# A change to a kernel

A Trainium2 kernel in raw Bass. Each change is traced through the code before it is run; then its result is given, and at the end why.

## The reference

~~~python
import numpy as np
import jax
import jax.numpy as jnp
def _softmax(x, axis=-1):
    return jax.nn.softmax(x, axis=axis)
def _gelu(x):
    return jax.nn.gelu(x, approximate=True)
def _silu(x):
    return jax.nn.silu(x)
def _sigmoid(x):
    return jax.nn.sigmoid(x)
def _layernorm(x, axis=-1, eps=1e-05):
    m = jnp.mean(x, axis=axis, keepdims=True)
    v = jnp.var(x, axis=axis, keepdims=True)
    return (x - m) / jnp.sqrt(v + eps)
def _scatter_add(tgt, idx, src, axis=0):
    return tgt.at[idx].add(src)
def _segment_sum(src, seg, n):
    return jax.ops.segment_sum(src, seg, n)
kernel_name = 'mk_adj_ffn_d1_adj_r2_445327'
def setup_inputs(seed: int=0):
    np.random.seed(seed)
    _w = jnp.asarray
    def _rec_inputs():
        import jax
        import jax.numpy as jnp
        _gk = jax.random.key(seed)
        x = -0.0002928 + 1 * jax.random.normal(jax.random.fold_in(_gk, 1), (4096, 256), jnp.float32)
        _a = jax.random.bernoulli(jax.random.fold_in(_gk, 2), 0.00390625, (4096, 4096))
        _a = jnp.logical_or(_a, jnp.swapaxes(_a, -1, -2))
        _a = jnp.logical_or(_a, jnp.eye(4096, dtype=bool))
        adj = _a.astype(jnp.int32)
        return (x, adj)
    x, adj = _rec_inputs()
    def _L0_gnn_setup():
        import jax, jax.numpy as jnp
        import numpy as np
        N, D_IN, D_OUT = (4096, 256, 256)
        key = jax.random.key(seed)
        ks = jax.random.split(key, 8)
        scale_in = 1.0 / np.sqrt(D_IN)
        scale_cat = 1.0 / np.sqrt(2 * D_OUT)
        return {'x': jax.random.normal(ks[0], (N, D_IN), dtype=jnp.float32), 'adj': jax.random.randint(ks[1], (N, N), 0, 2, dtype=jnp.int32), 'W_self': jax.random.uniform(ks[2], (D_IN, D_OUT), jnp.float32, -scale_in, scale_in), 'b_self': jax.random.uniform(ks[3], (D_OUT,), jnp.float32, -scale_in, scale_in), 'W_nb': jax.random.uniform(ks[4], (D_IN, D_OUT), jnp.float32, -scale_in, scale_in), 'b_nb': jax.random.uniform(ks[5], (D_OUT,), jnp.float32, -scale_in, scale_in), 'W_comb': jax.random.uniform(ks[6], (2 * D_OUT, D_OUT), jnp.float32, -scale_cat, scale_cat), 'b_comb': jax.random.uniform(ks[7], (D_OUT,), jnp.float32, -scale_cat, scale_cat)}
    _L0_gnn_all = _L0_gnn_setup()
    _L0_gnn_in = {k: v for k, v in _L0_gnn_all.items() if k in ('W_self', 'b_self', 'W_nb', 'b_nb', 'W_comb', 'b_comb')}
    del _L0_gnn_all
    def _L0_ffn_setup():
        import jax, jax.numpy as jnp
        import numpy as np
        B, T, D = (4, 1024, 256)
        E, H, K = (8, 256, 2)
        key = jax.random.key(seed)
        ks = jax.random.split(key, 8)
        s_in = 1.0 / np.sqrt(D)
        s_h = 1.0 / np.sqrt(H)
        return {'x': jax.random.normal(ks[0], (B, T, D), dtype=jnp.float32), 'Wg': jax.random.uniform(ks[1], (D, E), jnp.float32, -s_in, s_in), 'bg': jax.random.uniform(ks[2], (E,), jnp.float32, -s_in, s_in), 'W1': jax.random.uniform(ks[3], (E, D, H), jnp.float32, -s_in, s_in), 'b1': jax.random.uniform(ks[4], (E, H), jnp.float32, -s_in, s_in), 'W2': jax.random.uniform(ks[5], (E, H, H), jnp.float32, -s_h, s_h), 'b2': jax.random.uniform(ks[6], (E, H), jnp.float32, -s_h, s_h)}
    _L0_ffn_all = _L0_ffn_setup()
    _L0_ffn_in = {k: v for k, v in _L0_ffn_all.items() if k in ('Wg', 'bg', 'W1', 'b1', 'W2', 'b2')}
    del _L0_ffn_all
    return {'x': x, 'adj': adj, 'L0_gnn_W_self': _L0_gnn_in['W_self'], 'L0_gnn_b_self': _L0_gnn_in['b_self'], 'L0_gnn_W_nb': _L0_gnn_in['W_nb'], 'L0_gnn_b_nb': _L0_gnn_in['b_nb'], 'L0_gnn_W_comb': _L0_gnn_in['W_comb'], 'L0_gnn_b_comb': _L0_gnn_in['b_comb'], 'L0_ffn_Wg': _L0_ffn_in['Wg'], 'L0_ffn_bg': _L0_ffn_in['bg'], 'L0_ffn_W1': _L0_ffn_in['W1'], 'L0_ffn_b1': _L0_ffn_in['b1'], 'L0_ffn_W2': _L0_ffn_in['W2'], 'L0_ffn_b2': _L0_ffn_in['b2']}
def reference(x, adj, L0_gnn_W_self, L0_gnn_b_self, L0_gnn_W_nb, L0_gnn_b_nb, L0_gnn_W_comb, L0_gnn_b_comb, L0_ffn_Wg, L0_ffn_bg, L0_ffn_W1, L0_ffn_b1, L0_ffn_W2, L0_ffn_b2):
    import jax
    import jax.numpy as jnp
    def _L0_gnn_ref(x, adj, W_self, b_self, W_nb, b_nb, W_comb, b_comb):
        import jax, jax.numpy as jnp
        import numpy as np
        N, D_IN, D_OUT = (4096, 256, 256)
        mask = (adj > 0).astype(x.dtype)
        deg = jnp.sum(mask, axis=1, keepdims=True)
        agg = mask @ x / jnp.maximum(deg, 1.0)
        self_f = x @ W_self + b_self
        nb_f = agg @ W_nb + b_nb
        combined = jnp.concatenate([self_f, nb_f], axis=-1)
        out = combined @ W_comb + b_comb
        return jax.nn.relu(out)
    def _L0_ffn_ref(x, Wg, bg, W1, b1, W2, b2):
        import jax, jax.numpy as jnp
        import numpy as np
        B, T, D = (4, 1024, 256)
        E, H, K = (8, 256, 2)
        Bx, Tx, Dx = x.shape
        xf = x.reshape(-1, Dx)
        logits = xf @ Wg + bg
        topk_scores, topk_idx = jax.lax.top_k(logits, K)
        topk_w = jax.nn.softmax(topk_scores, axis=-1)
        h = jax.nn.gelu(jnp.einsum('nd,edh->neh', xf, W1) + b1, approximate=False)
        y = jnp.einsum('neh,ehf->nef', h, W2) + b2
        sel = jnp.take_along_axis(y, topk_idx[:, :, None], axis=1)
        out = jnp.sum(topk_w[:, :, None] * sel, axis=1)
        return out.reshape(Bx, Tx, -1)
    x = x + _L0_gnn_ref(_layernorm(x, axis=-1), adj, L0_gnn_W_self, L0_gnn_b_self, L0_gnn_W_nb, L0_gnn_b_nb, L0_gnn_W_comb, L0_gnn_b_comb)
    x = x + _L0_ffn_ref(_layernorm(x, axis=-1)[None], L0_ffn_Wg, L0_ffn_bg, L0_ffn_W1, L0_ffn_b1, L0_ffn_W2, L0_ffn_b2)[0]
    return x
_drawn_inputs = setup_inputs
def setup_inputs(seed=0):
    import zlib
    import numpy as np
    out = dict(_drawn_inputs(seed))
    spreads = {}
    factors = {'L0_gnn_b_self': 4.018, 'L0_gnn_b_nb': 3.623, 'L0_ffn_b1': 6.471}
    for name, (base, spread) in spreads.items():
        noise = np.random.default_rng([zlib.crc32(name.encode()), seed]).standard_normal(out[name].shape)
        drawn = base * np.exp(spread * noise) if base else spread * noise
        out[name] = jnp.asarray(drawn.astype(out[name].dtype))
    for name, factor in factors.items():
        out[name] = (out[name] * factor).astype(out[name].dtype)
    return out
~~~

## The kernel

This version passes the check below. Parts that the changes do not touch are left out, as marked.

~~~python
from contextlib import ExitStack
import concourse.bass as bass
from concourse import mybir
ALU = mybir.AluOpType
ACT = mybir.ActivationFunctionType
AX = mybir.AxisListType
F32 = mybir.dt.float32
F16 = mybir.dt.float16
F8 = mybir.dt.float8e4
BF16 = mybir.dt.bfloat16
I32 = mybir.dt.int32
U32 = mybir.dt.uint32
P = 128
Q = 32
G = P // Q
EPS = 1e-5
XS = 2.0 ** 11
def gnn_moe_kernel(nc, x, adj, W_self, b_self, W_nb, b_nb, W_comb, b_comb, Wg, bg, W1, b1, W2, b2, out):
    N, D = x.shape
    E, _, H = W1.shape
    NT = N // P
    B = 4
    NG = NT // B
    KT = D // P
    NQ = N // G
    TT = 2 * P
    CAP = N // 2 + TT
    EH = (N + E * (TT - 1)) // TT
    ET = 2 * EH
    DUM = EH - N // TT
    PART = E * CAP + DUM * TT
    RW = 2 * D + 4
    assert D == H == 2 * P and N % (G * P) == 0 and E == 8 and B == 4
    xs_dram = nc.dram_tensor("dispatched", (2 * PART, RW), F16, kind="Internal").ap()
    yp_dram = nc.dram_tensor("pair_out", (2 * N, D), F32, kind="Internal").ap()
    x_v = x.rearrange("(g k c e) d -> g k c (e d)", g=G, k=NG, c=Q, e=B)
    out_v = out.rearrange("(g k c e) d -> g k c (e d)", g=G, k=NG, c=Q, e=B)
    adj_q = adj.rearrange("n (g j) -> (n g) j", g=G)
    adj_v = adj.rearrange("(b k r e) (g j) -> k e g r b j", b=G, k=NG, r=Q, e=B, g=G)
    yp_v = yp_dram[0:2 * N, :].rearrange("(k p e) d -> k p (e d)", k=NG, p=P, e=2 * B)
    with ExitStack() as ctx:
        def sb(name, shape, dt):
            return ctx.enter_context(nc.sbuf_tensor(name, shape, dt))
        def sem(name):
            return ctx.enter_context(nc.semaphore(name))
        bank = [ctx.enter_context(nc.psum_tensor(f"bank{i}", [P, 512], F32)) for i in range(8)]
# ... lines 47 to 56 left out
        emr, fms = bank[7][:, 2 * B * E:2 * B * E + 3], bank[6][:, 0:3]
        x_sb = sb("x_sb", [P, NT, D], F32)
        rows = sb("rows", [P, NT * RW], F16)
        row16 = rows[:, :].rearrange("p (t d) -> p t d", t=NT)
# ... lines 61 to 133 left out
        NQT = N // 2 // TT
# ... lines 135 to 145 left out
        def cut_setup(n):
            cuts[0] += n
            assert cuts[0] <= 2 * E * KT * H
            return setup_mem[:, cuts[0] - n:cuts[0]]
# ... lines 150 to 159 left out
        def cut(n):
            cuts[1] += n
            assert cuts[1] <= 8 * NQ
            return ring[:, cuts[1] - n:cuts[1]]
        R = 4
# ... lines 165 to 168 left out
        exT = cut(2 * TT * KT).bitcast(F16).rearrange("p (a q n) -> p a (q n)", a=2, q=4)
        ysb = rows_f[:, 0:2 * R, 0:D].rearrange("p (a s) n -> p a s n", s=2)
        yin = [m.bitcast(F32).rearrange("p (a e k n) -> p a e k n", a=2, e=B, k=2)[:, a] for m in
               (z_lo[:, :, :].rearrange("p t n -> p (t n)"), maskT[:, :, :].rearrange("p a n -> p (a n)")) for a in range(2)]
        Y = len(yin)
# ... lines 174 to 189 left out
        s_agh, s_agl, s_atp, s_aev, s_zp = (sem(n) for n in (
            "agg_hi", "agg_lo", "agg_and_self_transposed", "agg_and_self_copied", "combined_product"))
        s_adj = [sem(f"adj_loaded{i}") for i in range(4)]
        s_mD, s_mA, s_T, s_mm = sem("mask_by_vector"), sem("mask_by_scalar"), sem("mask_transposed"), sem("neighbours_summed")
        s_dg, s_ts, s_x1, s_s2, s_ve2, s_rs2 = (sem(n) for n in (
            "degree_chain", "acc_read", "x1_made", "stats2_chain", "variance2", "rstd2"))
        s_xh2, s_hi2, s_lo2, s_tp2, s_xT2, s_lgp = (sem(n) for n in (
            "normalised2", "hi2", "lo2", "transposed2", "transposed2_copied", "logits_product"))
        s_lg = sem("logits")
        s_rc, s_both, s_sl, s_rkp, s_slot = (sem(n) for n in ("route_chain", "one_hots", "slot_chain", "ranks", "slots"))
        s_sc = [sem("first_half_dispatched"), sem("second_half_dispatched")]
        s_ew, s_emx, s_emr, s_ech, s_es, s_eh, s_el = (sem(n) for n in (
            "expert_weights_loaded", "expert_max", "expert_max_sums", "expert_chain", "expert_scales",
            "expert_hi", "expert_lo"))
        s_tch, s_tab, s_dum = (sem(n) for n in ("table_chain", "tables", "dummies_written"))
        s_padw = [sem("first_pads_written"), sem("second_pads_written")]
        s_wd, s_wx, s_wc, s_wm = sem("logit_gap"), sem("gap_exp"), sem("mix_chain"), sem("mix_weights")
        s_er = [sem(f"expert_rows_loaded{i}") for i in range(R)]
        s_etp, s_idc, s_exT, s_ehp, s_eg, s_ehi, s_elo, s_eyp, s_ey = (sem(n) for n in (
            "e_transposed", "e_numbers_copied", "e_transposed_copied", "e_hidden_product", "e_hidden", "e_hidden_hi", "e_hidden_lo",
            "e_out_product", "e_out"))
        s_ysc = [sem(f"outputs_scattered{i}") for i in range(R)]
        s_yl, s_o1, s_o2, s_out = [sem(f"pairs_loaded{i}") for i in range(Y)], sem("first_added"), sem("second_added"), sem("out_written")
        s_ps, s_pa = sem("outputs_scaled"), sem("added_by_pool")
        class Chain:
            def __init__(self, eng, s, base):
                self.eng, self.s, self.base, self.n = eng, s, base, 0
            def __call__(self, ins):
                self.n += 1
                ins.then_inc(self.s, 1)
                self.eng.wait_ge(self.s, self.base + self.n)
        def flat(a, t):
            return a[:, at(t), :].rearrange("p o n -> p (o n)")
        def spread(a, n=B):
            return a[:, :].rearrange("p (o e) -> p o e", o=1).to_broadcast((P, n, E))
        def at(t, n=1):
            return slice(t, t + n) if isinstance(t, int) else bass.ds(t, n)
        def div(t, u, known, lag, n):
            return (known - lag) // n if known is not None else (unroll[0] // n) * kreg[0] + (u - lag) // n
        kreg, unroll = [None], [B]
        AGG, EVAC, X1, NORM, LOGIT, SCORE, HOT, SLOT = 3, 4, 5, 6, 7, 8, 11, 13
        PA, PZ, PT, PL, PR = 1, 2, 4, 5, 10
        EMAX, ESCALE, ESPLIT, PM = 2, 3, 4, 1
        GATE_STEPS = NT + SLOT - B + 1
        def steps(eng, step, peel, end, total=None, tail=0):
            total = NT if total is None else total
            run(eng, step, ((peel, total // B - tail),), end)
        def run(eng, step, loops, end, n=B, done=0):
            for a, b in loops:
                for t in range(done, n * a):
                    step(t, t, t)
                with eng.Fori(a, b) as k:
                    kreg[0], unroll[0] = k, n
                    for e in range(n):
                        step(n * k + e, e, None)
                done = n * b
            for t in range(done, end):
                step(t, t, t)
        LAST_RANKS, EARLY_PE, EARLY_DVE = NT + PR - B, 2, 1
        TAB1 = 7
        def live(known, lag, total=None):
            total = NT if total is None else total
            return known is None or 0 <= known - lag < total
        def write_pad(eng, h, e):
            row = eng.value_load(padrow[0:1, h, e:e + 1], min_val=0, max_val=2 * PART - TT)
            eng.dma_start(xs_dram[bass.ds(row, TT), :].rearrange("(p s) n -> p s n", s=2),
                          pad[:, :, :].to_broadcast((P, 2, RW))).then_inc(s_padw[h], 16)
        HI_DVE, LO_DVE = 24, 24
        def z_row(t):
            return z_hi[:, at(t), 0:D].rearrange("p o d -> p (o d)")
        def hi_made(eng, t):
            if t < HI_DVE:
                eng.wait_ge(s_hiA, t + 1)
            else:
                eng.wait_ge(s_hiD, t - HI_DVE + 1)
        def lo_made(eng, t):
            if t < LO_DVE:
                eng.wait_ge(s_loP, t + 1)
            else:
                eng.wait_ge(s_loD, t - LO_DVE + 1)
        def load_experts(eng, held, lags, t, u, known):
            kept = {j: r for j, r in held.get("tiles", {}).items() if u > 0}
            held["tiles"] = {}
            for lag in lags:
                if live(known, lag, ET):
                    held[lag] = kept.get(u - lag)
                    if held[lag] is None:
                        held[lag] = eng.value_load(tab[0:1, 1, at(t - lag)], min_val=0, max_val=E - 1)
                    kept[u - lag] = held[lag]
            held["tiles"] = {j: r for j, r in kept.items() if j > u - max(lags)}
        XCUT = (0, 1, 2, 4, 6, NG)
        def load_x(eng, i, quadrants):
            a, b = XCUT[i:i + 2]
            for g in quadrants:
                eng.dma_start(x_sb[Q * g:Q * g + Q, B * a:B * b, :].rearrange("p (k e) d -> p k (e d)", e=B),
                              x_v[g, a:b].rearrange("k c n -> c k n")).then_inc(s_x[i], 16)
        def apart(eng):
            eng.nop(nofuse=True)
        block = ctx.enter_context(nc.Block())
        @block.sync
        def _(sp):
            for i in range(len(XCUT) - 1):
                load_x(sp, i, (0, 1))
            def load_adj(t):
                s = 2 * (t % 2)
                if t >= 2:
                    sp.wait_ge(s_mD, t - 1)
                for g in range(G):
                    sp.dma_start(stage[Q * g:Q * g + Q, s], adj_v[t // B, t % B, g, :, 0:2, :]).then_inc(s_adj[s], 16)
            def load_expert(k):
                if k:
                    sp.wait_ge(s_el, 2 * k)
                for w, m in enumerate((W1, W2)):
                    sp.dma_start(wst[:, w], m[k].rearrange("(t p) n -> p t n", p=P)).then_inc(s_ew, 16)
            def write_dummy(i):
                q = i // DUM * PART + E * CAP + i % DUM * TT
                sp.dma_start(xs_dram[q:q + TT, :].rearrange("(p s) n -> p s n", s=2),
                             pad[:, :, :].to_broadcast((P, 2, RW))).then_inc(s_dum, 16)
# ... lines 308 to 327 left out
            def part_written(h):
                sp.wait_ge(s_padw[h], 16 * E)
                sp.wait_ge(s_sc[h], 16 * NT)
            def load_rows(t, u, known):
# ... lines 332 to 335 left out
                a = u % R
                if known is None or known >= R:
                    sp.wait_ge(s_etp, t - R + 1)
                    sp.wait_ge(s_idc, t - R + 1)
                    apart(sp)
                row = sp.value_load(tab[0:1, 0, at(t)], min_val=0, max_val=2 * PART - TT)
                sp.dma_start(erow[:, a], xs_dram[bass.ds(row, TT), :].rearrange("(p s) n -> p s n", s=2)).then_inc(s_er[a], 16)
                if known == R - 1:
                    sp.wait_ge(s_mm, NT)
# ... lines 345 to 352 left out
            PADS = range(7, 7 + E)
            PAIRS = range(EH + 7, EH + 7 + 2 * Y, 2)
            def load_pairs(k):
                first = k < NG // 2
                if k in (0, NG // 2):
                    for a in range(R):
                        sp.wait_ge(s_ysc[a], 32 * -(-((EH if first else ET) - a) // R))
                if not first:
                    sp.wait_ge(s_o2, B * (k - Y + 1))
                sp.dma_start(yin[k % Y].rearrange("p e k n -> p (e k n)"), yp_v[k]).then_inc(s_yl[k % Y], 16)
            run(sp, load_rows, ((4, 5), (6, 7)), ET)
            for k in range(NG // 2, NG):
                load_pairs(k)
            for k in range(NG // 2, NG):
                sp.wait_ge(s_o2, NT // 2 + (B - 1) * (k - NG // 2 + 1))
                sp.wait_ge(s_pa, 2 * (k - NG // 2 + 1))
                for g in range(G):
                    sp.dma_start(out_v[g, k], x_sb[Q * g:Q * g + Q, B * k:B * k + B, :].rearrange("p e d -> p (e d)")).then_inc(s_out, 16)
            sp.wait_ge(s_out, 16 * G * NG)
        @block.gpsimd
        def _(pool):
# ... lines 374 to 393 left out
            def rstd(k):
                pool.wait_ge(s_ve, k + 1)
                gp.tensor_tensor(rs[:, at(B * k, B)], ve[:, at(B * k, B)], mhalf[:, :], ALU.pow).then_inc(s_rs, 1)
                pool.wait_ge(s_rs, k + 1)
                gp.tensor_tensor(nbx[:, at(B * k, B)], mean[:, at(B * k, B)], rs[:, at(B * k, B)], ALU.mult).then_inc(s_nb, 1)
            def gather(t):
                s = 2 * (t % 2) + 1
                if t >= 2:
                    pool.wait_ge(s_mA, t - 1)
                for b in (2, 3):
                    gp.indirect_dma_start(
                        out=stage[:, s, b - 2, :], out_offset=None, in_=adj_q[:, :],
                        in_offset=bass.IndirectOffsetOnAxis(ap=gidx[:, 0:1], axis=0),
                        element_offset=(b * NQ + t // B * P + t % B) * N).then_inc(s_adj[s], 16)
            def dispatch(t):
                pool.wait_ge(s_lo2, t + 1)
                pool.wait_ge(s_hi2, t + 1)
                pool.wait_ge(s_slot, t // B + 1)
                for c in range(2):
                    gp.indirect_dma_start(
                        out=xs_dram[:, :], out_offset=bass.IndirectOffsetOnAxis(ap=slot[:, t, c:c + 1], axis=0),
                        in_=rows_f[:, t, :].bitcast(F16), in_offset=None).then_inc(s_sc[t // (NT // 2)], 16)
            def lo(t):
                hi_made(pool, t)
                apart(pool)
                gp.tensor_tensor(flat(z_lo, t), xh[:, t % 4, :], z_row(t), ALU.subtract).then_inc(s_loP, 1)
            rstd(0)
            rstd(1)
            for t in range(LO_DVE):
                if t % B == 0 and t // B + 2 < NG:
                    rstd(t // B + 2)
                lo(t)
                if t in (5, 13):
                    gather(t // 8)
            pool.dma_start(b1c[:, :, :], b1.rearrange("e (t p) -> p e t", p=P), allow_slow_non_contiguous=True).then_inc(s_b12, 16)
            pool.wait_ge(s_pad, 2)
            sent = 0
            for s in range(GATE_STEPS + 1):
                if 0 <= s - X1 < NT:
                    t = s - X1
                    pool.wait_ge(s_ve2, t + 1)
                    gp.tensor_tensor(rs[:, t:t + 1], ve[:, t:t + 1], mhalf[:, 0:1], ALU.pow).then_inc(s_rs2, 1)
                if s + 2 < NT:
                    gather(s + 2)
                for _ in range(1 if s < NT - 2 else 2):
                    if sent < B * ((s - SLOT) // B + 1):
                        dispatch(sent)
                        sent += 1
            def scatter(t, u, known):
                a = u % R
                pool.wait_ge(s_idc, t + 1)
                pool.wait_ge(s_ey, t + 1)
                apart(pool)
                for s in range(2):
                    gp.indirect_dma_start(
                        out=yp_dram[:, :], out_offset=bass.IndirectOffsetOnAxis(ap=enum[:, a, s:s + 1], axis=0),
                        in_=ysb[:, a, s, :], in_offset=None, bounds_check=2 * N - 1, oob_is_err=False).then_inc(s_ysc[a], 16)
            steps(pool, scatter, 1, ET, ET)
            for k in range(NG // 2, NG):
                for c in range(2):
                    pool.wait_ge(s_ps, 2 * (k - NG // 2) + c + 1)
                    if c:
                        pool.wait_ge(s_pa, 2 * (k - NG // 2) + 1)
                    gp.tensor_tensor(x_sb[:, B * k + B - 1, :], x_sb[:, B * k + B - 1, :], yin[k % Y][:, B - 1, c, :], ALU.add).then_inc(s_pa, 1)
        @block.scalar
        def _(act):
            sc = nc.scalar
            for i in range(len(XCUT) - 1):
                load_x(act, i, (2, 3))
            for w, m in enumerate((W_self, W_nb)):
                act.dma_start(wraw[:, w], m.rearrange("(t p) n -> p t n", p=P)).then_inc(s_w, 16)
            act.dma_start(wraw[:, 2:4].rearrange("p w t n -> p (w t) n"),
                          W_comb.rearrange("(t p) n -> p t n", p=P)).then_inc(s_w, 16)
            act.wait_ge(s_cst, 1)
            sc.activation(unused[:, :], m100[:, :], ACT.Sigmoid)
            def masks(t, u, known):
                s = 2 * (u % 2) + 1
                act.wait_ge(s_adj[s], 32 * (div(t, u, known, 0, 2) + 1))
                if known is None or known >= 2:
                    act.wait_ge(s_T, t - 1)
                apart(act)
                sc.activation(mask[:, u % 2, 2:4, :], stage[:, s], ACT.Sigmoid, bias=m100[:, 0:1], scale=200.0,
                              saturate=False).then_inc(s_mA, 1)
            for t in range(NT):
                if t >= 4:
                    lo_made(act, t - 4)
                if t % B == 0:
                    act.wait_ge(s_nb, t // B + 1)
                sc.activation(xh[:, t % 4, :], flat(x_sb, t), ACT.Identity, bias=nbx[:, at(t)],
                              scale=rs[:, at(t)]).then_inc(s_xh, 1)
                if 0 < t <= HI_DVE:
                    act.wait_ge(s_xh, t)
                    sc.copy(z_row(t - 1), xh[:, (t - 1) % 4, :]).then_inc(s_hiA, 1)
            masks(0, 0, 0)
            for w in range(2):
                act.wait_ge(s_wtp, w + 1)
                sc.copy(wT[:, w].rearrange("p t n -> p (t n)"), wps[w][:, :]).then_inc(s_wtc, 1)
            masks(1, 1, 1)
            act.wait_ge(s_scw, 1)
            for w in range(KT):
                sc.activation(wf[:, 0, w, :], fold[w][:, :], ACT.Copy, scale=scw[:, 0:1]).then_inc(s_wfh, 1)
            def main_step(t, u, known):
# ... lines 496 to 499 left out
                if live(known, EVAC):
                    act.wait_ge(s_atp, t - EVAC + 1)
                    if known is None or known - EVAC >= 1:
                        act.wait_ge(s_zp, t - EVAC)
                    apart(act)
                    sc.copy(aT[:, :], etp16[0]).then_inc(s_aev, 1)
                if live(known, LOGIT):
                    act.wait_ge(s_tp2, t - LOGIT + 1)
                    if known is None or known - LOGIT >= 1:
                        act.wait_ge(s_lgp, t - LOGIT)
                    apart(act)
                    sc.copy(xT[:, :], tp2[:, :]).then_inc(s_xT2, 1)
                if live(known, NORM):
                    act.wait_ge(s_xh2, t - NORM + 1)
                    apart(act)
                    sc.copy(row16[:, at(t - NORM), 0:D].rearrange("p o d -> p (o d)"), xh[:, (u - NORM) % 2, :]).then_inc(s_hi2, 1)
                if live(known, 0) and known not in (0, 1):
                    masks(t, u, known)
                if u % B == ESPLIT % B and live(known, ESPLIT):
                    expert_hi(div(t, u, known, ESPLIT, B))
            def expert_hi(k):
                act.wait_ge(s_es, k + 1)
                for w in range(2):
                    sc.activation(w12[:, at(k), w, 0].rearrange("p o t n -> p (o t n)"), wst[:, w].rearrange("p t n -> p (t n)"),
                                  ACT.Copy, scale=s12[:, w:w + 1]).then_inc(s_eh, 1)
            act.wait_ge(s_cp, 1)
            steps(act, main_step, 3, NT + LOGIT, tail=1)
            act.wait_ge(s_wd, 1)
            sc.activation(wexp[:, :], wdif[:, :], ACT.Exp).then_inc(s_wx, 1)
            sc.activation(unused[:, :], m100[:, :], ACT.Gelu)
            def expert_step(t, u, known):
                if known == TAB1:
                    act.wait_ge(s_tab, 4)
                ex = act.value_load(tab[0:1, 1, at(t)], min_val=0, max_val=E - 1)
                if known is None or known >= 2:
                    act.wait_ge(s_elo, t - 1)
                for h in range(KT):
                    act.wait_ge(s_ehp, 2 * t + h + 1)
                    sc.activation(ehid[:, u % 2, h, :], hps[2 * (u % 2) + h][:, 0:TT], ACT.Gelu,
                                  bias=b1c[:, bass.ds(ex, 1), h], scale=sc1[:, bass.ds(ex, 1)]).then_inc(s_eg, 1)
                act.wait_ge(s_eg, 2 * t + 2)
                if known is None or known >= 2:
                    act.wait_ge(s_eyp, t - 1)
                sc.activation(ehl[:, u % 2, 0].rearrange("p t n -> p (t n)"), ehid[:, u % 2].rearrange("p t n -> p (t n)"),
                              ACT.Copy, scale=shs[:, bass.ds(ex, 1)]).then_inc(s_ehi, 1)
            act.wait_ge(s_tab, 2)
            act.wait_ge(s_b12, 16)
            steps(act, expert_step, 2, ET, ET)
            with act.Fori(0, NG // 2) as k:
                act.wait_ge(s_o2, B * k + B)
                for g in range(G):
                    act.dma_start(out_v[g, bass.ds(k, 1)].rearrange("o c n -> (o c) n"),
                                  x_sb[Q * g:Q * g + Q, bass.ds(B * k, B), :].rearrange("p e d -> p (e d)")).then_inc(s_out, 16)
            act.wait_ge(s_wm, 1)
            for k in range(NG // 2, NG):
                act.wait_ge(s_yl[k % Y], 16 * (k // Y + 1))
                for c in range(2):
                    sc.activation(yin[k % Y][:, B - 1, c, :], yin[k % Y][:, B - 1, c, :], ACT.Copy,
                                  scale=wts[:, c, B * k + B - 1:B * k + B]).then_inc(s_ps, 1)
        @block.vector
        def _(dve):
            v = nc.vector
            def stats_a(k):
                for e in range(B):
                    v.bn_stats(st6[:, e, :], flat(x_sb, B * k + e)).then_inc(s_st, 1)
                dve.wait_ge(s_st, 2 * B * k + B)
                for e in range(B):
                    if e == 0:
                        apart(dve)
                    v.bn_aggr(mv[:, e, :], st6[:, e, :]).then_inc(s_st, 1)
                dve.wait_ge(s_st, 2 * B * (k + 1))
                v.tensor_scalar(mean[:, at(B * k, B)], mv[:, :, 0], -1.0, None, ALU.mult)
                v.tensor_scalar(ve[:, at(B * k, B)], mv[:, :, 1],
                                EPS, XS ** -2, ALU.add, ALU.mult).then_inc(s_ve, 1)
            def powers(ch, out_, inv, mx):
                ch(v.tensor_scalar(mx, mx, 1e-30, None, ALU.max))
                ch(v.tensor_scalar(out_.bitcast(U32), mx.bitcast(U32), 0x7F800000, None, ALU.bitwise_and))
                ch(v.reciprocal(inv, out_))
            dve.wait_ge(s_io, 5)
            v.tensor_scalar(identf[:, :], diff[:, :], 0.0, None, ALU.is_equal).then_inc(s_idt, 1)
            v.tensor_scalar(ident[:, :], diff[:, :], 0.0, None, ALU.is_equal).then_inc(s_idt, 1)
            v.tensor_scalar(upper[:, :], diff[:, :], 0.0, None, ALU.is_gt).then_inc(s_idt, 1)
            v.memset(ones[:, :], 1.0).then_inc(s_idt, 1)
            v.memset(m100[:, :], -100.0).then_inc(s_cst, 1)
            v.memset(onesE[:, :], 1.0).then_inc(s_cst, 1)
            v.memset(z_hi[:, :, D:D + 1], 1.0).then_inc(s_cst, 1)
            v.memset(base[:, :, :], 0.0)
            v.memset(carry[:, :], 1.0).then_inc(s_cst, 1)
            dve.wait_ge(s_cst, 4)
            for k in (0, NG // 2):
                v.memset(carry[:, k:k + 1], 0.0).then_inc(s_cst, 1)
            for k in range(NG):
                if k in XCUT:
                    dve.wait_ge(s_x[XCUT.index(k)], 16 * G)
                stats_a(k)
            def masks(t, u, known):
                s = 2 * (u % 2)
                if known is None or known >= 2:
                    dve.wait_ge(s_T, t - 1)
                dve.wait_ge(s_adj[s], 64 * (div(t, u, known, 0, 2) + 1))
                apart(dve)
                v.tensor_scalar(mask[:, u % 2, 0:2, :], stage[:, s], 0.0, None, ALU.is_gt, saturate=False).then_inc(s_mD, 1)
            def mask_transpose(t, u, known):
                dve.wait_ge(s_mD, t + 1)
                dve.wait_ge(s_mA, t + 1)
                if known is None or known >= 4:
                    dve.wait_ge(s_mm, t - 3)
                v.transpose(maskT32[u % 4], mask32[u % 2]).then_inc(s_T, 1)
# ... lines 608 to 627 left out
            dve.wait_ge(s_cp, 1)
            v.tensor_tensor(const_bc[:, :], cbank[:, 0:D], const_bc[:, :], ALU.add).then_inc(s_cb, 1)
            dve.wait_ge(s_fmr, 1)
            ch = Chain(dve, s_fch, 0)
# ... lines 632 to 644 left out
            def main_step(t, u, known):
                if live(known, NORM):
                    i = t - NORM
                    dve.wait_ge(s_rs2, i + 1)
                    if known is None or known - NORM >= 2:
                        dve.wait_ge(s_hi2, i - 1)
                    v.tensor_scalar(xh[:, (u - NORM) % 2, :], flat(x_sb, i), mv2[:, (u - NORM) % 4, 0:1], rs[:, at(i)],
                                    ALU.subtract, ALU.mult).then_inc(s_xh2, 1)
                if live(known, AGG):
# ... lines 654 to 658 left out
                if live(known, X1):
                    j, r = t - X1, (u - X1) % 4
                    dve.wait_ge(s_zp, j + 1)
                    v.scalar_tensor_tensor(tsum[:, r % 2, :], zb, scw[:, 2:3], const_bc[:, :], ALU.mult, ALU.add).then_inc(s_ts, 1)
                if live(known, AGG):
                    dve.wait_ge(s_agh, g_ + 1)
                    v.scalar_tensor_tensor(row16[:, at(g_), D:2 * D].rearrange("p o d -> p (o d)"), p[:, 0:D], rdeg[:, q:q + 1],
                                           row16[:, at(g_), 0:D].rearrange("p o d -> p (o d)"), ALU.mult, ALU.subtract).then_inc(s_agl, 1)
                if live(known, X1):
                    dve.wait_ge(s_ts, j + 1)
                    v.scalar_tensor_tensor(flat(x_sb, j), tsum[:, r % 2, :], 0.0, flat(x_sb, j), ALU.max, ALU.add).then_inc(s_x1, 1)
                if live(known, NORM):
                    dve.wait_ge(s_hi2, i + 1)
                    v.tensor_tensor(row16[:, at(i), D:2 * D].rearrange("p o d -> p (o d)"), xh[:, (u - NORM) % 2, :],
                                    row16[:, at(i), 0:D].rearrange("p o d -> p (o d)"), ALU.subtract).then_inc(s_lo2, 1)
                if live(known, X1):
                    dve.wait_ge(s_x1, j + 1)
                    apart(dve)
                    v.bn_stats(st6[:, r, :], flat(x_sb, j)).then_inc(s_s2, 1)
                    dve.wait_ge(s_s2, 2 * j + 1)
                    apart(dve)
                    v.bn_aggr(mv2[:, r, :], st6[:, r, :]).then_inc(s_s2, 1)
                    dve.wait_ge(s_s2, 2 * j + 2)
                    v.tensor_scalar(ve[:, at(j)], mv2[:, r, 1:2], EPS, XS ** -2, ALU.add, ALU.mult).then_inc(s_ve2, 1)
                if live(known, 0) and known not in (0, 1):
                    masks(t, u, known)
# ... lines 685 to 691 left out
                if live(known, SCORE):
                    i = t - SCORE
                    dve.wait_ge(s_lgp, i + 1)
                    v.scalar_tensor_tensor(lg[:, (u - SCORE) % B, :], lbank[(u - SCORE) % 2][:, 0:E], scw[:, 3:4], bg_bc[:, :],
                                           ALU.mult, ALU.add).then_inc(s_lg, 1)
                if u % B == HOT % B and live(known, HOT):
                    choose(div(t, u, known, HOT, B))
# ... lines 699 to 702 left out
            def expert_max(k):
                dve.wait_ge(s_ew, 32 * (k + 1))
                dve.wait_ge(s_b12, 16)
                for w in range(2):
                    v.tensor_reduce(emx[:, w:w + 1], wst[:, w].rearrange("p t n -> p (t n)"), AX.X, ALU.max, apply_absolute_value=True)
                v.tensor_reduce(emx[:, 2:3], flat(b1c, k), AX.X, ALU.max, apply_absolute_value=True).then_inc(s_emx, 1)
            def expert_scales(k):
                dve.wait_ge(s_emr, k + 1)
                ch = Chain(dve, s_ech, 5 * k)
                v.tensor_copy(ecl[:, 0:2], emr[:, 0:2])
                ch(v.tensor_copy(ecl[:, 2:3], emr[:, 2:3]))
                ch(v.scalar_tensor_tensor(ecl[:, 2:3], emr[:, 0:1], float(D), ecl[:, 2:3], ALU.mult, ALU.add))
                powers(ch, ep2[:, :], ein[:, :], ecl[:, :])
                v.tensor_scalar(sc1[:, at(k)], ep2[:, 0:1], 2.0 ** -14 / XS, None, ALU.mult)
                v.tensor_scalar(shs[:, at(k)], ein[:, 2:3], 2.0 ** 14, None, ALU.mult)
                v.scalar_tensor_tensor(sc2[:, at(k)], ep2[:, 2:3], 2.0 ** -28, ep2[:, 1:2], ALU.mult, ALU.mult)
                v.tensor_scalar(s12[:, :], ein[:, 0:2], 2.0 ** 14, None, ALU.mult).then_inc(s_es, 1)
            def expert_lo(k):
                dve.wait_ge(s_eh, 2 * k + 2)
                for w in range(2):
                    v.scalar_tensor_tensor(w12[:, at(k), w, 1].rearrange("p o t n -> p (o t n)"),
                                           wst[:, w].rearrange("p t n -> p (t n)"), s12[:, w:w + 1],
                                           w12[:, at(k), w, 0].rearrange("p o t n -> p (o t n)"),
                                           ALU.mult, ALU.subtract).then_inc(s_el, 1)
            def choose(k):
# ... lines 728 to 743 left out
                ch(last)
                ch(v.tensor_tensor(both[:, :, :], hot[:, 0], hot[:, 1], ALU.add))
                ch(v.tensor_scalar(base[:, 0, :], base[:, B, :], carry[:, at(k)], None, ALU.mult))
                for b_ in range(B - 1):
                    ch(v.tensor_tensor(base[:, b_ + 1, :], base[:, b_, :], both[:, b_, :], ALU.add))
                v.tensor_tensor(base[:, B, :], base[:, B - 1, :], both[:, B - 1, :], ALU.add).then_inc(s_both, 1)
                assert ch.n == HN
            HN = 6 + B - 1
            def slots(k):
                dve.wait_ge(s_rkp, k + 1)
                ch = Chain(dve, s_sl, 3 * k)
                ch(v.tensor_tensor(rk[:, :, :], rbank[:, 0:B * E].rearrange("p (b e) -> p b e", b=B),
                                   region[:, at(k), :].to_broadcast((P, B, E)), ALU.add))
                v.tensor_copy(cntt[:, at(k), :].rearrange("p o e -> p (o e)"), tbank)
                for c in range(2):
                    last = v.tensor_tensor(pick[:, c], hot[:, c], rk[:, :, :], ALU.mult)
                ch(last)
                ch(v.tensor_reduce(slotf[:, :, :], pick[:, :, :, :], AX.X, ALU.add))
                v.tensor_copy(slot[:, at(B * k, B), :].rearrange("p t c -> p c t"), slotf[:, :, :]).then_inc(s_slot, 1)
            TCH = (0, 3, 6)
            def table(h, part):
                ch = Chain(dve, s_tch, TCH[part] + 7 * h)
                count, mine = cntt[:, NG // 2 * (h + 1) - 1, :], slice(EH * h, EH * h + EH)
                if part == 0:
                    dve.wait_ge(s_iot, 3)
                    ch(v.tensor_tensor(cmpq[:, :, :], count.rearrange("p (e o) -> p e o", o=1).to_broadcast((P, E, NQT)),
                                       q256[:, :].rearrange("p (o q) -> p o q", o=1).to_broadcast((P, E, NQT)), ALU.is_gt))
                    ch(v.tensor_reduce(nti[:, :], cmpq[:, :, :], AX.X, ALU.add))
                    v.tensor_scalar(coef[:, :], nti[:, :], -float(TT), float(CAP), ALU.mult, ALU.add)
                    ch(v.tensor_tensor_scan(cinc[:, :], onesE[:, :], nti[:, :], 0.0, ALU.mult, ALU.add))
                if part == 1:
                    ch(v.tensor_tensor(tge[:, :, :], tio[:, :].rearrange("p (t o) -> p t o", o=1).to_broadcast((P, EH, E)),
                                       spread(cinc, EH), ALU.is_ge))
                    ch(v.tensor_reduce(texp[:, mine], tge[:, :, :], AX.X, ALU.add))
                    ch(v.tensor_tensor(tge[:, :, :], tge[:, :, :], spread(coef, EH), ALU.mult))
                if part == 2:
                    ch(v.tensor_reduce(tjmp[:, :], tge[:, :, :], AX.X, ALU.add))
                    v.tensor_tensor(tab[:, 0, mine], tior[:, h, :], tjmp[:, :], ALU.add)
                    v.tensor_scalar(tab[:, 1, mine], texp[:, mine], float(E - 1), None, ALU.min)
                    v.tensor_tensor(padrow[:, h, :], count, region[:, NG // 2 * h, :], ALU.add).then_inc(s_tab, 2)
            steps(dve, main_step, 4, NT + HOT - B + 1, tail=1)
            v.tensor_tensor(wdif[:, :], m12[:, :, 1], m12[:, :, 0], ALU.subtract).then_inc(s_wd, 1)
            def mix_weights():
                dve.wait_ge(s_wx, 1)
                ch = Chain(dve, s_wc, 0)
                ch(v.tensor_scalar(wden[:, :], wexp[:, :], 1.0, None, ALU.add))
                ch(v.reciprocal(wts[:, 0, :], wden[:, :]))
                v.tensor_tensor(wts[:, 1, :], wexp[:, :], wts[:, 0, :], ALU.mult).then_inc(s_wm, 1)
            expert_of = {}
            def expert_step(t, u, known):
# ... lines 794 to 796 left out
                if live(known, 0, ET):
                    dve.wait_ge(s_etp, t + 1)
                    if known is None or known >= 2:
                        dve.wait_ge(s_ehp, 2 * t - 2)
                    v.tensor_copy(exT[:, u % 2, :], etp16[u % 2]).then_inc(s_exT, 1)
                if live(known, 3, ET):
# ... lines 803 to 805 left out
                    dve.wait_ge(s_eyp, j + 1)
                    if known is None or known - 3 >= R:
                        dve.wait_ge(s_ysc[a], 32 * div(t, u, known, 3, R))
                    v.scalar_tensor_tensor(ysb[:, a, :, :], fold[(u - 3) % 2][:, :].rearrange("p (s n) -> p s n", s=2),
                                           sc2[:, bass.ds(ex, 1)], b2_bc[:, bass.ds(ex, 1), :].to_broadcast((P, 2, H)),
                                           ALU.mult, ALU.add).then_inc(s_ey, 1)
                if live(known, 1, ET):
                    j, r, ex = t - 1, (u - 1) % 2, expert_of[1]
                    dve.wait_ge(s_ehi, j + 1)
                    v.scalar_tensor_tensor(ehl[:, r, 1].rearrange("p t n -> p (t n)"), ehid[:, r].rearrange("p t n -> p (t n)"),
                                           shs[:, bass.ds(ex, 1)], ehl[:, r, 0].rearrange("p t n -> p (t n)"),
                                           ALU.mult, ALU.subtract).then_inc(s_elo, 1)
                    a = (u - 1) % R
                    if known is None or known - 1 >= R:
                        dve.wait_ge(s_ysc[a], 32 * div(t, u, known, 1, R))
                    v.scalar_tensor_tensor(enum[:, a, :], erow32[:, a, :, D + 1], texp[:, at(j)], erow32[:, a, :, D],
                                           ALU.not_equal, ALU.add).then_inc(s_idc, 1)
                if known == 2:
                    mix_weights()
# ... lines 825 to 828 left out
            COMBINE = EH + 8
            def combine(t, n, before):
                k = t // B
                dve.wait_ge(s_yl[k % Y], 16 * (k // Y + 1))
                for c, done in ((0, s_o1), (1, s_o2)):
                    for i in range(t, t + n):
                        if c:
                            dve.wait_ge(s_o1, before + i - t + 1)
                        v.scalar_tensor_tensor(flat(x_sb, i), yin[k % Y][:, i % B, c, :], wts[:, c, at(i)], flat(x_sb, i),
                                               ALU.mult, ALU.add).then_inc(done, 1)
            for t in range(EARLY_DVE):
                expert_step(t, t, t)
            for t in range(NT + HOT - B + 1, GATE_STEPS):
                main_step(t, t, t)
            run(dve, expert_step, ((2, COMBINE // B),), ET + 3, done=EARLY_DVE)
            for k in range(NG // 2):
                combine(NT // 2 + B * k, B - 1, NT // 2 + (B - 1) * k)
        @block.tensor
        def _(pe):
            mm = nc.tensor.matmul
            PARTS = ((0, 0), (1, 0), (0, 1))
# ... lines 850 to 873 left out
            def neighbours(u, half, first):
                n = NT // 2
                for i in range(n * half, n * half + n):
                    if first:
                        lo_made(pe, i)
                    a = maskT8[u % 4][:, i // B, :, i % B]
                    mm(acc[u % 2][:, 0:D + 1], a, z_hi[:, i, :], start=(i == 0), stop=False)
                    last = mm(acc[u % 2][:, 0:D], a, z_lo[:, i, :], start=False, stop=(i == NT - 1))
                return last
            def product(out_, lhs, w, first, final):
                n = 0
                for xp, wp in PARTS:
                    for kt in range(KT):
                        last = mm(out_, lhs(xp * KT + kt), w(wp, kt), start=(first and n == 0), stop=(final and n == 3 * KT - 1))
                        n += 1
                return last
            def main_step(t, u, known):
                if live(known, 0):
                    pe.wait_ge(s_T, t + 1)
                    if known is None or known >= 2:
                        pe.wait_ge(s_agl, t - 1)
                    apart(pe)
                    neighbours(u, 0, known == 0)
                if u % B == PM and live(known, PM):
                    k = div(t, u, known, PM, B)
                    pe.wait_ge(s_emx, k + 1)
                    if known is None or known - PM >= 3 * B:
                        pe.wait_ge(s_slot, k - 2)
                    mm(emr, ones[:, :], emx[:, 0:3], start=True, stop=True).then_inc(s_emr, 1)
                if live(known, PZ):
# ... lines 904 to 906 left out
                    pe.wait_ge(s_aev, j + 1)
                    if known is None or known - PZ >= 1:
                        pe.wait_ge(s_ts, j)
                    product(zb, lambda q: aT[:, (2 * KT + q) * P:(2 * KT + q) * P + P], lambda wp, kt: wf[:, wp, kt, 0:D], True, False)
                    product(zb, lambda q: aT[:, q * P:q * P + P], lambda wp, kt: wf[:, wp, kt, D:2 * D], False, True).then_inc(s_zp, 1)
                if live(known, 0):
                    neighbours(u, 1, known == 0).then_inc(s_mm, 1)
                if live(known, PA):
                    j = t - PA
                    pe.wait_ge(s_agl, j + 1)
                    if known is None or known - PA >= 1:
                        pe.wait_ge(s_aev, j)
                    apart(pe)
# ... lines 920 to 925 left out
                if live(known, PT):
                    j = t - PT
                    pe.wait_ge(s_lo2, j + 1)
                    if known is None or known - PT >= 1:
                        pe.wait_ge(s_xT2, j)
                    apart(pe)
# ... lines 932 to 935 left out
                if live(known, PL):
                    j = t - PL
                    pe.wait_ge(s_xT2, j + 1)
                    if known is None or known - PL >= 2:
                        pe.wait_ge(s_lg, j - 1)
                    product(lbank[(u - PL) % 2][:, 0:E], lambda q: xT[:, q * P:q * P + P], lambda wp, kt: wg_s[:, wp, kt, :],
                            True, True).then_inc(s_lgp, 1)
                if u % B == PR % B and live(known, PR):
                    k = div(t, u, known, PR, B)
                    pe.wait_ge(s_both, k + 1)
                    pe.wait_ge(s_es, k + 3 if known is None else min(k + 3, E))
                    mm(rbank[:, 0:B * E], upper[:, :], both[:, :, :].rearrange("p b e -> p (b e)"), start=True, stop=False)
                    mm(rbank[:, 0:B * E], ones[:, :], base[:, 0:B, :].rearrange("p b e -> p (b e)"), start=False, stop=True)
                    mm(tbank, ones[:, :], base[:, B, :], start=True, stop=True).then_inc(s_rkp, 1)
            pe.wait_ge(s_idt, 2)
# ... lines 951 to 953 left out
            def expert_step(t, u, known):
# ... lines 955 to 969 left out
                if live(known, 1, ET):
# ... lines 971 to 973 left out
                    for h in range(KT):
                        n = 0
                        for xp, wp in PARTS:
                            for kt in range(KT):
                                w = w12[:, bass.ds(ex, 1), 0, wp, kt, h * P:h * P + P].rearrange("p o n -> p (o n)")
                                last = mm(hps[2 * r + h][:, 0:TT], w, exT[:, r, (xp * KT + kt) * TT:(xp * KT + kt + 1) * TT],
                                          start=(n == 0), stop=(n == 3 * KT - 1))
# ... lines 981 to 1003 left out
_INS = ['x', 'adj', 'L0_gnn_W_self', 'L0_gnn_b_self', 'L0_gnn_W_nb', 'L0_gnn_b_nb', 'L0_gnn_W_comb', 'L0_gnn_b_comb',
        'L0_ffn_Wg', 'L0_ffn_bg', 'L0_ffn_W1', 'L0_ffn_b1', 'L0_ffn_W2', 'L0_ffn_b2']
def kernel(**inputs):
# ... lines 1007 to 1012 left out
    for name in _INS:
        a = _np.ascontiguousarray(inputs[name])
        arrays[f"in_{name}_dram"] = a
        args.append(nc.dram_tensor(f"in_{name}_dram", a.shape, _mybir.dt.from_np(a.dtype), kind="ExternalInput").ap())
    args.append(nc.dram_tensor("out_0_dram", inputs['x'].shape, _mybir.dt.float32, kind="ExternalOutput").ap())
# ... lines 1018 to 1021 left out
~~~

## The check

Each version is built for the chip and then run in the instruction-level simulator with its race detector on. The run must end, and the outputs must be finite and agree with the reference within bounds. A version can fail by a data race, a semaphore race, a deadlock, NaN or inf, wrong values, a read of memory that it has not written, or a refusal by the build. The simulator fills memory that was never written with NaN and refuses most reads of bytes that still belong to an earlier tile.

## Change 1, to the kernel above

~~~diff
--- before.py
+++ after.py
@@ -447,7 +447,7 @@
                 for s in range(2):
                     gp.indirect_dma_start(
                         out=yp_dram[:, :], out_offset=bass.IndirectOffsetOnAxis(ap=enum[:, a, s:s + 1], axis=0),
-                        in_=ysb[:, a, s, :], in_offset=None, bounds_check=2 * N - 1, oob_is_err=False).then_inc(s_ysc[a], 16)
+                        in_=ysb[:, a, s, :], in_offset=None, bounds_check=2 * N - 1, oob_is_err=False, compute_op=ALU.add).then_inc(s_ysc[a], 16)
             steps(pool, scatter, 1, ET, ET)
             for k in range(NG // 2, NG):
                 for c in range(2):
~~~

### Trace

1. The diff has one hunk. In `scatter(t, u, known)` on the gpsimd queue, the indirect DMA from `ysb[:, a, s, :]` to `yp_dram` gains `compute_op=ALU.add`. Touched: DRAM `yp_dram` of shape (2N, D) = (8192, 256) F32, SBUF `ysb`, indices `enum[:, a, s:s + 1]`, semaphores `s_ysc[a]`. Shapes, increments and bounds are as before.

2. Legality on the engine. The DMA is issued from gpsimd, the software path. The Trainium skill's DMA page says that accumulate during DMA is available there only. Source `ysb` is a view of `rows_f`, whose bitcast to F16 in `dispatch` shows it as a 4-byte view; `yp_dram` is F32. No cast arises if that view is F32, so accumulate with equal dtypes is plausible. DRAM destination with SBUF source is the scatter form. Nothing printed makes the build refuse it.

3. What does the accumulate read? It reads the destination row in `yp_dram` and writes row + source. Who writes `yp_dram` before that? It is declared `nc.dram_tensor("pair_out", (2 * N, D), F32, kind="Internal")`. Printed uses: `yp_v = yp_dram[0:2 * N, :]...` as source in `load_pairs` (`yin[...] , yp_v[k]`), and `out=yp_dram[:, :]` in `scatter`. No printed line writes zeros to it. `write_pad` and `write_dummy` both write `xs_dram`, not `yp_dram`.

4. Could a left-out part initialise it? asks about left-out parts: the left-out ranges include setup on sync and gpsimd (lines 308 to 327, 374 to 393), which cannot be read. The former scatter was a plain overwrite, and every row of the pair table, 2N = 8192 rows, gets one output: each token has two chosen experts, and each pair has one number. An initialising write of 8192 × 256 × 4 = 8 MiB would have had no purpose in the passing code. The printed lines show no such writer.

5. First trip, t = 0, u = 0, a = 0: `pool.wait_ge(s_idc, 1)`, `pool.wait_ge(s_ey, 1)`, then two DMAs, s = 0 and s = 1, each up to 128 rows. Each row with an index of at most 8191 is read from `yp_dram` first. Those bytes have never been written, so the simulator has them as NaN. NaN + value = NaN. A middle trip, t = 16, a = 0, does the same for other rows, and so does the last, ET - 1: EH = (4096 + 8·255) // 256 = 23, ET = 46, so t = 45, a = 1.

6. Padding rows: `enum` is `(erow32[.., D + 1] not_equal texp) + erow32[.., D]`, bounded by `bounds_check=2 * N - 1, oob_is_err=False`. Rows whose number exceeds 8191 are skipped and touch nothing. That keeps them out of the accumulate as well.

7. Is there a race between accumulates? Two DMAs, s = 0 and s = 1, may be in flight together, and up to R = 4 slots may overlap. The Trainium skill's DMA page warns that an accumulate loses another write to the same bytes. Do they share bytes? Each pair number is unique across tiles, so the actual rows are disjoint. A detector that takes the whole `yp_dram[:, :]` as the destination would have met overlapping writes already in the plain form; the added part is a read of the same region. A detector that is lenient to write against write from indirect scatters but not to read against write would report B at s = 1 against s = 0. That treatment is not visible in the code, so this remains a possible earlier report, not a certain one.

8. The source side: `ysb[:, a, s, :]` is reused after `dve.wait_ge(s_ysc[a], 32 * div(...))`. At t = 7 on the vector engine, j = 4, a = 0: `32 * ((7 - 3) // 4)` = 32, equal to two DMAs of 16. The increments are unchanged, so that wait still covers both DMAs of trip 0.

9. Consumer: `load_pairs(0)` waits `s_ysc[a]` for the first half, 32 · ceil((23 - a) / 4), giving 192 for a = 0, then loads `yp_v[0]` into `yin[0]`. With NaN rows, `combine` multiplies by `wts` and adds to `x_sb`, and `out` receives NaN. Ends and deadlocks do not change, as no wait moved.

10. How is it named? The root is a read of DRAM that was never written; its symptom is NaN. The SBUF or DRAM contents before writing are NaN, which a plain DMA read passes on; a finite check then finds NaN on the way or in the output. An explicit uninitialised-read refusal is the alternative label, G. The described simulator fills unwritten memory with NaN, so the NaN symptom likely comes first.

11. Weighing: on every schedule the accumulate reads rows of `pair_out` that no printed line has written, so failure is close to certain. A race report is possible only through the detector's treatment of step 7. The forecast is that NaN turns up on the way to the output, with G as the close second.

Verdict before the run: it produces NaN or inf (chance of passing: 4 in 100).

### Result

The version produced NaN or inf.

~~~text
NonfiniteError: pair_out has 262144 nan elements, 100%
~~~

## Trying a fix

Steps 3 to 5 found this: accumulation begins on unwritten `pair_out`. The message's 262144 elements are one `yp_v[k]` load, 128 · 8 · 256, all NaN. All 8192 rows need zeros before the first scatter; `x_sb[:, NT - 1]` supplies them before its own load.

~~~diff
--- before.py
+++ after.py
@@ -212,4 +212,5 @@
         s_yl, s_o1, s_o2, s_out = [sem(f"pairs_loaded{i}") for i in range(Y)], sem("first_added"), sem("second_added"), sem("out_written")
         s_ps, s_pa = sem("outputs_scaled"), sem("added_by_pool")
+        s_z0, s_yz = sem("zero_source_made"), sem("pairs_zeroed")
         class Chain:
             def __init__(self, eng, s, base):
@@ -290,4 +291,11 @@
         def _(sp):
             for i in range(len(XCUT) - 1):
+                if i == len(XCUT) - 2:
+                    sp.wait_ge(s_z0, 1)
+                    for k in range(NG):
+                        q = 2 * B * P * k
+                        sp.dma_start(yp_dram[q:q + 2 * B * P, :].rearrange("(p e) d -> p e d", e=2 * B),
+                                     x_sb[:, NT - 1:NT, :].to_broadcast((P, 2 * B, D))).then_inc(s_yz, 16)
+                    sp.wait_ge(s_yz, 16 * NG)
                 load_x(sp, i, (0, 1))
             def load_adj(t):
@@ -449,4 +457,5 @@
                         out=yp_dram[:, :], out_offset=bass.IndirectOffsetOnAxis(ap=enum[:, a, s:s + 1], axis=0),
                         in_=ysb[:, a, s, :], in_offset=None, bounds_check=2 * N - 1, oob_is_err=False, compute_op=ALU.add).then_inc(s_ysc[a], 16)
+            pool.wait_ge(s_yz, 16 * NG)
             steps(pool, scatter, 1, ET, ET)
             for k in range(NG // 2, NG):
@@ -460,4 +469,6 @@
             sc = nc.scalar
             for i in range(len(XCUT) - 1):
+                if i == len(XCUT) - 2:
+                    act.wait_ge(s_yz, 16 * NG)
                 load_x(act, i, (2, 3))
             for w, m in enumerate((W_self, W_nb)):
@@ -576,4 +587,5 @@
                 ch(v.tensor_scalar(out_.bitcast(U32), mx.bitcast(U32), 0x7F800000, None, ALU.bitwise_and))
                 ch(v.reciprocal(inv, out_))
+            v.memset(x_sb[:, NT - 1, :], 0.0).then_inc(s_z0, 1)
             dve.wait_ge(s_io, 5)
             v.tensor_scalar(identf[:, :], diff[:, :], 0.0, None, ALU.is_equal).then_inc(s_idt, 1)
~~~

Eight DMAs of 1024 rows zero all of `yp_dram`; the scatter waits for 128. Both queues hold the last x load for the same count, so the zero source is not overwritten early, and no wait forms a cycle. No SBUF is added. The remaining risk is a race report between neighbouring accumulates, whose rows are disjoint but whose declared destination is the whole tensor; the first run reached a pair load without one. Chance of passing: 80 in 100.

The patched version passed the check.

The run confirms that zeroing all 8192 rows before the first scatter cures the fault with the accumulate kept, and no race was reported between the scatters; the patched version was not run on a chip. That their rows are disjoint rests on left-out lines. The patch holds the last `x_sb` load, and what follows it on the sync and scalar queues, until the zeroing has landed. The pool's wait repeats an order that already follows through that load and `s_ve`; no run tested it alone.

## Why change 1 failed

The deciding rule comes from the Trainium skill's DMA page: an accumulate reads its destination and writes it later. The NaN fill is the checker's rule. Before the change, the plain scatter overwrote each pair row without reading it, so old contents did not matter.

A chip run was not made. With no initialising write, the add would take whatever the HBM held, so the results would depend on old contents; they would be right only if those bytes happened to be zero.

The trace in hindsight. The forecast was right. Step 3 decided it by asking who writes `yp_dram` first, and step 5 carried the fill through the add.

Step 10 is false where it says a NaN is something "which a plain DMA read passes on": the count in the message matches one `yp_v[k]` load, and the report stopped the run there. The chain in step 9 through `combine` to `out` was therefore not seen.

Step 4 inferred the absence of an initialiser in left-out lines; the 100% NaN supports it. Unique pair numbers in steps 4 and 7 also rest on left-out lines. The possible race of step 7 did not appear: the patched version keeps the accumulate and passed with the race detector on.

To carry over. When a scatter DMA changes from plain copy to accumulate, find the write that initialises every row it adds to, and see that the first add is ordered after that write, because the add reads rows that the overwrite never needed to read.
